# Gate rows moved to paired PSUM sums, an ACT copy and an in-place DVE bound per batch, with batch 0 of ACT and DVE reordered

A Trainium2 kernel in raw Bass, reviewed for correctness before it was run.

## The reference

~~~python
import numpy as np
import jax
import jax.numpy as jnp
def _softmax(x, axis=-1):
    return jax.nn.softmax(x, axis=axis)
def _gelu(x):
    return jax.nn.gelu(x, approximate=True)
def _silu(x):
    return jax.nn.silu(x)
def _sigmoid(x):
    return jax.nn.sigmoid(x)
def _layernorm(x, axis=-1, eps=1e-05):
    m = jnp.mean(x, axis=axis, keepdims=True)
    v = jnp.var(x, axis=axis, keepdims=True)
    return (x - m) / jnp.sqrt(v + eps)
def _scatter_add(tgt, idx, src, axis=0):
    return tgt.at[idx].add(src)
def _segment_sum(src, seg, n):
    return jax.ops.segment_sum(src, seg, n)
kernel_name = 'mk_adaln_d1_jaxref_r4_bd0e4c'
def setup_inputs(seed: int=0):
    np.random.seed(seed)
    _w = jnp.asarray
    def _L0_attn_setup():
        import jax, jax.numpy as jnp
        import numpy as np
        B, S, D = (4, 1024, 256)
        H = 8
        DK = D // H
        DV = D // H
        KLEPE = 5
        ROPE_BASE = 10000.0
        def rotate_half(x):
            x1, x2 = jnp.split(x, 2, axis=-1)
            return jnp.concatenate([-x2, x1], axis=-1)
        def rope_sin_cos(seq_len, dim):
            inv_freq = 1.0 / ROPE_BASE ** (jnp.arange(0, dim, 2, dtype=jnp.float32) / dim)
            freqs = jnp.arange(seq_len, dtype=jnp.float32)[:, None] * inv_freq[None, :]
            emb = jnp.concatenate([freqs, freqs], axis=-1)
            return (jnp.sin(emb), jnp.cos(emb))
        def mala_attn(q, k, v):
            sin, cos = rope_sin_cos(q.shape[1], q.shape[-1])
            sin, cos = (sin[None, :, None, :], cos[None, :, None, :])
            q = q * cos + rotate_half(q) * sin
            k = k * cos + rotate_half(k) * sin
            scale = q.shape[-1] ** (-0.5)
            seq_len = q.shape[1]
            kv = jnp.einsum('bshd,bshe->bhde', k, v)
            ksum = k.sum(axis=1)
            vsum = v.sum(axis=1)
            num = jnp.einsum('bshd,bhde->bshe', q, kv) * scale + vsum[:, None, :, :]
            den = jnp.einsum('bshd,bhd->bsh', q, ksum) * scale + seq_len
            return num / den[..., None]
        def lepe_conv(v, w, b):
            Bb, Ss = (v.shape[0], v.shape[1])
            x = v.transpose(0, 2, 3, 1).reshape(Bb, H * DV, Ss)
            y = jax.lax.conv_general_dilated(x, w, window_strides=(1,), padding=[(KLEPE // 2, KLEPE // 2)], dimension_numbers=('NCH', 'OIH', 'NCH'), feature_group_count=H * DV)
            y = y + b[None, :, None]
            return y.reshape(Bb, H, DV, Ss).transpose(0, 3, 1, 2)
        key = jax.random.key(seed)
        ks = jax.random.split(key, 8)
        w = 0.02
        return {'hidden_states': jax.random.normal(ks[0], (B, S, D), dtype=jnp.float32), 'Wq': jax.random.normal(ks[1], (D, D), dtype=jnp.float32) * w, 'Wk': jax.random.normal(ks[2], (D, D), dtype=jnp.float32) * w, 'Wv': jax.random.normal(ks[3], (D, D), dtype=jnp.float32) * w, 'Wg': jax.random.normal(ks[4], (D, D), dtype=jnp.float32) * w, 'Wo': jax.random.normal(ks[5], (D, D), dtype=jnp.float32) * w, 'lepe_w': jax.random.normal(ks[6], (D, 1, KLEPE), dtype=jnp.float32) * 0.1, 'lepe_b': jnp.zeros((D,), dtype=jnp.float32)}
    _L0_attn_in = _L0_attn_setup()
    def _L0_ffn_setup():
        import jax, jax.numpy as jnp
        import numpy as np
        H = 256
        E = 32
        I = 128
        TOP_K = 6
        IS = 256
        NORM_MIN = 1e-12
        B, S = (2, 256)
        key = jax.random.key(seed)
        ks = jax.random.split(key, 8)
        sc = 0.02
        return {'hidden_states': jax.random.normal(ks[0], (B, S, H), jnp.float32), 'router_weight': jax.random.normal(ks[1], (E, H), jnp.float32) * sc, 'e_score_bias': jnp.zeros((E,), jnp.float32), 'gate_up_proj': jax.random.normal(ks[2], (E, 2 * I, H), jnp.float32) * sc, 'down_proj': jax.random.normal(ks[3], (E, H, I), jnp.float32) * sc, 'shared_gate_w': jax.random.normal(ks[4], (IS, H), jnp.float32) * sc, 'shared_up_w': jax.random.normal(ks[5], (IS, H), jnp.float32) * sc, 'shared_down_w': jax.random.normal(ks[6], (H, IS), jnp.float32) * sc}
    _L0_ffn_in = _L0_ffn_setup()
    _L0_c = _w((lambda *s: np.random.randn(*s).astype(np.float32) * 0.05)(4, 256))
    _L0_wmod = _w((lambda *s: np.random.randn(*s).astype(np.float32) * 0.05)(256, 6 * 256) * 256 ** (-0.5))
    _d = {'L0_attn_hidden_states': _L0_attn_in['hidden_states'], 'L0_attn_Wq': _L0_attn_in['Wq'], 'L0_attn_Wk': _L0_attn_in['Wk'], 'L0_attn_Wv': _L0_attn_in['Wv'], 'L0_attn_Wg': _L0_attn_in['Wg'], 'L0_attn_Wo': _L0_attn_in['Wo'], 'L0_attn_lepe_w': _L0_attn_in['lepe_w'], 'L0_attn_lepe_b': _L0_attn_in['lepe_b'], 'L0_ffn_router_weight': _L0_ffn_in['router_weight'], 'L0_ffn_e_score_bias': _L0_ffn_in['e_score_bias'], 'L0_ffn_gate_up_proj': _L0_ffn_in['gate_up_proj'], 'L0_ffn_down_proj': _L0_ffn_in['down_proj'], 'L0_ffn_shared_gate_w': _L0_ffn_in['shared_gate_w'], 'L0_ffn_shared_up_w': _L0_ffn_in['shared_up_w'], 'L0_ffn_shared_down_w': _L0_ffn_in['shared_down_w'], 'L0_c': _L0_c, 'L0_wmod': _L0_wmod}
    _x0 = _d['L0_attn_hidden_states']
    _d['L0_attn_hidden_states'] = jax.random.normal(jax.random.fold_in(jax.random.key(seed), 1), (4, 1024, 256), dtype=_x0.dtype)
    del _x0
    return _d
def reference(L0_attn_hidden_states, L0_attn_Wq, L0_attn_Wk, L0_attn_Wv, L0_attn_Wg, L0_attn_Wo, L0_attn_lepe_w, L0_attn_lepe_b, L0_ffn_router_weight, L0_ffn_e_score_bias, L0_ffn_gate_up_proj, L0_ffn_down_proj, L0_ffn_shared_gate_w, L0_ffn_shared_up_w, L0_ffn_shared_down_w, L0_c, L0_wmod):
    def _L0_attn_ref(hidden_states, Wq, Wk, Wv, Wg, Wo, lepe_w, lepe_b):
        import jax, jax.numpy as jnp
        import numpy as np
        B, S, D = (4, 1024, 256)
        H = 8
        DK = D // H
        DV = D // H
        KLEPE = 5
        ROPE_BASE = 10000.0
        def rotate_half(x):
            x1, x2 = jnp.split(x, 2, axis=-1)
            return jnp.concatenate([-x2, x1], axis=-1)
        def rope_sin_cos(seq_len, dim):
            inv_freq = 1.0 / ROPE_BASE ** (jnp.arange(0, dim, 2, dtype=jnp.float32) / dim)
            freqs = jnp.arange(seq_len, dtype=jnp.float32)[:, None] * inv_freq[None, :]
            emb = jnp.concatenate([freqs, freqs], axis=-1)
            return (jnp.sin(emb), jnp.cos(emb))
        def mala_attn(q, k, v):
            sin, cos = rope_sin_cos(q.shape[1], q.shape[-1])
            sin, cos = (sin[None, :, None, :], cos[None, :, None, :])
            q = q * cos + rotate_half(q) * sin
            k = k * cos + rotate_half(k) * sin
            scale = q.shape[-1] ** (-0.5)
            seq_len = q.shape[1]
            kv = jnp.einsum('bshd,bshe->bhde', k, v)
            ksum = k.sum(axis=1)
            vsum = v.sum(axis=1)
            num = jnp.einsum('bshd,bhde->bshe', q, kv) * scale + vsum[:, None, :, :]
            den = jnp.einsum('bshd,bhd->bsh', q, ksum) * scale + seq_len
            return num / den[..., None]
        def lepe_conv(v, w, b):
            Bb, Ss = (v.shape[0], v.shape[1])
            x = v.transpose(0, 2, 3, 1).reshape(Bb, H * DV, Ss)
            y = jax.lax.conv_general_dilated(x, w, window_strides=(1,), padding=[(KLEPE // 2, KLEPE // 2)], dimension_numbers=('NCH', 'OIH', 'NCH'), feature_group_count=H * DV)
            y = y + b[None, :, None]
            return y.reshape(Bb, H, DV, Ss).transpose(0, 3, 1, 2)
        Bb, Ss, _ = hidden_states.shape
        q = (hidden_states @ Wq.T).reshape(Bb, Ss, H, DK)
        k = (hidden_states @ Wk.T).reshape(Bb, Ss, H, DK)
        v = (hidden_states @ Wv.T).reshape(Bb, Ss, H, DV)
        o_gate = hidden_states @ Wg.T
        o = mala_attn(q, k, v) + lepe_conv(v, lepe_w, lepe_b)
        o = o.reshape(Bb, Ss, H * DV) * o_gate
        return o @ Wo.T
    def _L0_ffn_ref(hidden_states, router_weight, e_score_bias, gate_up_proj, down_proj, shared_gate_w, shared_up_w, shared_down_w):
        import jax, jax.numpy as jnp
        import numpy as np
        H = 256
        E = 32
        I = 128
        TOP_K = 6
        IS = 256
        NORM_MIN = 1e-12
        B, S = (2, 256)
        b, s, h = hidden_states.shape
        x = hidden_states.reshape(-1, h)
        T = x.shape[0]
        shared_out = jax.nn.silu(x @ shared_gate_w.T) * (x @ shared_up_w.T) @ shared_down_w.T
        xf = x.astype(jnp.float32)
        router_logits = xf @ router_weight.T
        routing_weights = jax.nn.softmax(router_logits, axis=-1)
        corrected = routing_weights + e_score_bias
        _, top_idx = jax.lax.top_k(corrected, TOP_K)
        top_w = jnp.take_along_axis(routing_weights, top_idx, axis=-1)
        top_w = top_w / jnp.clip(top_w.sum(axis=-1, keepdims=True), NORM_MIN)
        top_w = top_w.astype(x.dtype)
        combine = jnp.zeros((T, E), x.dtype).at[jnp.arange(T)[:, None], top_idx].add(top_w)
        gu = jnp.einsum('th,eih->tei', x, gate_up_proj)
        gate, up = jnp.split(gu, 2, axis=-1)
        hmid = jax.nn.silu(gate) * up
        y = jnp.einsum('tei,ehi->teh', hmid, down_proj)
        out = jnp.einsum('teh,te->th', y, combine) + shared_out
        return out.reshape(b, s, h)
    x = L0_attn_hidden_states
    mod = (_silu(L0_c) @ L0_wmod).reshape(L0_c.shape[0], 6, 1, -1)
    sa, ca, ga, sb, cb, gb = (mod[:, 0], mod[:, 1], mod[:, 2], mod[:, 3], mod[:, 4], mod[:, 5])
    ga = (2 * (ga >= 0) - 1) * jnp.maximum(jnp.abs(ga), 0.25)
    gb = (2 * (gb >= 0) - 1) * jnp.maximum(jnp.abs(gb), 0.25)
    h = _layernorm(x, axis=-1) * (1 + ca) + sa
    x = x + ga * _L0_attn_ref(h, L0_attn_Wq, L0_attn_Wk, L0_attn_Wv, L0_attn_Wg, L0_attn_Wo, L0_attn_lepe_w, L0_attn_lepe_b)
    h = _layernorm(x, axis=-1) * (1 + cb) + sb
    x = x + gb * _L0_ffn_ref(h, L0_ffn_router_weight, L0_ffn_e_score_bias, L0_ffn_gate_up_proj, L0_ffn_down_proj, L0_ffn_shared_gate_w, L0_ffn_shared_up_w, L0_ffn_shared_down_w)
    return x
_drawn_inputs = setup_inputs
def setup_inputs(seed=0):
    import zlib
    import numpy as np
    out = dict(_drawn_inputs(seed))
    spreads = {'L0_attn_lepe_b': (0.0, 0.8), 'L0_ffn_e_score_bias': (0.0, 0.8)}
    factors = {'L0_attn_Wq': 8.0,
     'L0_attn_Wk': 8.0,
     'L0_attn_Wv': 8.0,
     'L0_attn_Wg': 8.0,
     'L0_attn_Wo': 8.0,
     'L0_attn_lepe_w': 8.0,
     'L0_ffn_router_weight': 8.0,
     'L0_ffn_gate_up_proj': 8.0,
     'L0_ffn_down_proj': 8.0,
     'L0_ffn_shared_gate_w': 8.0,
     'L0_ffn_shared_up_w': 8.0,
     'L0_ffn_shared_down_w': 8.0,
     'L0_c': 8.0,
     'L0_wmod': 8.0}
    for name, (base, spread) in spreads.items():
        noise = np.random.default_rng([zlib.crc32(name.encode()), seed]).standard_normal(out[name].shape)
        drawn = base * np.exp(spread * noise) if base else spread * noise
        out[name] = jnp.asarray(drawn.astype(out[name].dtype))
    for name, factor in factors.items():
        out[name] = (out[name] * factor).astype(out[name].dtype)
    return out
~~~

## The kernel before

This version passed the check below.

Parts that the change does not touch are left out, as marked.

~~~python
from contextlib import ExitStack
import numpy as np
import concourse.bass as bass
from concourse import mybir
F32 = mybir.dt.float32
I32 = mybir.dt.int32
U32 = mybir.dt.uint32
ALU = mybir.AluOpType
ACT = mybir.ActivationFunctionType
AX_X = mybir.AxisListType.X
PE, DVE, ACTE, SP = mybir.EngineType.PE, mybir.EngineType.DVE, mybir.EngineType.Activation, mybir.EngineType.SP
P = 128
B, S, D = 4, 1024, 256
H, DK = 8, 32
HW = DK // 2
C = D // P
HC = H // C
VW = P + 2
TILES = S // P
HALF = 512
HALVES = S // HALF
TPH = HALF // P
PAIRS = TILES // 2
T = B * S
NT = T // P
TAPS = 5
PAD = TAPS // 2
E, I, TOPK = 32, 128, 6
WCOLS = C * 2 * I + D
DOWN = C * 2 * I
MOD = 6 * D
EPS = 1e-5
GATE_MIN = 0.25
NORM_MIN = 1e-12
SENTINEL, MARK = -3e38, -2e38
RSQRT_SEED = float(0x5F3759DF)
ROW = D + 2 * E
REGION = T + P
BLOCKS = T * TOPK // P + E
OUT_ROWS = TOPK * T
BUF = 8
ROUNDS = BLOCKS // BUF
FIN = 4
AHEAD = 16
BY_DVE, BY_PE = [0, 1, 2, 3], [4, 5]
EVERY = 3
LAPS = 2
UNROLL = LAPS * BUF
PART = TPH
PARTS = NT // PART
ORDER = [0, 1, PARTS - 2, PARTS - 1] + list(range(2, PARTS - 2))
BEFORE = 4
LAST = list(range(BEFORE, PARTS))
TAIL = [0, 1, LAST[0], 2, LAST[1], 3, LAST[2], LAST[3]]
assert sorted(TAIL) == list(range(PARTS))
CLEAR = FIN - 1
FULL = (T - S) * TOPK // P - E
assert FULL == BLOCKS // 2 and FULL % UNROLL == 0
def adaln_block_kernel(nc, x, w_q, w_k, w_v, w_g, w_o, lepe_w, lepe_b, w_router, e_bias, w_experts,
                       w_sg, w_su, w_sd, c_t, w_mod, rope_dim, consts, rank_consts, out):
    ctx = ExitStack()
    with ctx:
        def sb(name, shape, dt=F32):
            return ctx.enter_context(nc.sbuf_tensor(name, shape, dt))
        def psum(name, shape):
            return ctx.enter_context(nc.psum_tensor(name, shape, F32))
        def sem(name):
            return ctx.enter_context(nc.semaphore(name))
        rows = nc.dram_tensor("expert_rows", ((E + 1) * REGION, ROW), F32, kind="Internal").ap()
        h2_cols = nc.dram_tensor("h2_cols", (PARTS - 2, P, C, HALF), F32, kind="Internal").ap()
        outs = nc.dram_tensor("expert_outs", (OUT_ROWS, D), F32, kind="Internal").ap()
# ... lines 72 to 99 left out
        ARENA = 40448
        arena = sb("arena", [P, ARENA])
        at = [0]
        def take(*shape, overlay=None, rows_=P):
            n = int(np.prod(shape))
            o = at[0] if overlay is None else overlay
# ... lines 106 to 128 left out
        EARLY = at[0] // WCOLS
        wo = take(C, D)
        lw = take(C, TAPS)
        lb = take(C)
        ct = take(C, B)
        sc = take(C, B)
        turn_at = at[0]
        turned = take(C, HALF)
        straight = take(C, HALF)
        xhat = take(TILES, D, overlay=turn_at)
        num = take(HALVES, C, HALF)
        qt = take(C, S)
        gt = take(C, S)
        lepe_at = at[0]
        lepe = take(C, S)
        lepe_rows = take(TILES, D, overlay=lepe_at)
        vsum_h = take(C, HALVES)
        vsum = take(C)
# ... lines 147 to 151 left out
        h1t = take(C, S)
        at[0] = max(at[0], wall_end)
        wr = take(C, E)
        mod_col = take(4 * C, B)
        h2t_at = at[0]
        h2t = take(C, S)
        yb = take(BUF, D, overlay=h2t_at)
        h2_at = at[0]
        h2 = take(TILES, D)
        rden_x = take(TILES, P, overlay=h2_at + TILES * D // 2, rows_=TILES * H)
        wgu = take(4, DOWN, overlay=h2_at)
        hrow_at = at[0]
        hrow_odd = take(TILES, ROW)
        wmod = take(C, MOD, overlay=h2t_at)
        sc_b = take(C * B, P, overlay=h2t_at + C * MOD)
        assert C * MOD + C * B * P <= C * S + TILES * D
        gate_tmp = take(2, D, overlay=hrow_at)
        routing_at = at[0]
        ebias = take(E)
        neg_means, sq, rs_v, rs_y, rs_t, shifts = (take(4 * TILES) for _ in range(6))
        FIRST_AT, SECOND_AT = [0, 0, 1, 3], 2
        mx = take(TILES)
        logit_at = at[0]
        logit = take(TILES, E)
        prob = take(TILES, E)
        psm = take(TILES)
        score = take(TILES, E + 2)
        left_at = at[0]
        left = take(TILES, E + 2)
# ... lines 181 to 185 left out
        tok = take(TILES)
        tab_of = [take(3, FULL, overlay=left_at, rows_=1), take(3, FULL, overlay=counted_at, rows_=1)]
        started = take(FULL, overlay=counted_at + 3 * FULL, rows_=E)
        assert left_at + 3 * FULL <= left_at + TILES * (E + 2) + TILES * 8
        routing_end, at[0] = at[0], routing_at
        xbt = take(2, C * P)
        hsil = take(2, P)
        hmid = take(2, P)
        at[0] = max(at[0], routing_end)
        wsg = take(C, D)
        wsu = take(C, D)
        wsd = take(C, D)
        ring_at = at[0]
        xb = take(BUF, ROW)
        hrow_even = take(TILES, ROW, overlay=ring_at)
        assert BUF == TILES
        at[0] = max(at[0], ring_at + 2 * C * HALF)
        hrows = [hrow_even, hrow_odd]
        LATE_AT = h1_at - C * HALF
        LATE = E - LATE_AT // WCOLS
        late = [take(C, HALF, overlay=LATE_AT + i * C * HALF) for i in range(3)]
        xb_end = take(BUF, ROW, overlay=hrow_at)
        in_ranks = take(C, HALF, overlay=routing_at + 4 * C * P)
# ... lines 209 to 289 left out
        GATES = 2 * D
        MOD_LOADS = [(ct, c_t), (wmod[:, :, 0:GATES], w_mod[:, :, 0:GATES])]
        PROJ_LOADS = [(cst[:], consts), (wq, w_q), (wk, w_k), (rdim, rope_dim), (wv, w_v), (wg, w_g)]
        LOADS = [(rcst[:], rank_consts), (wo, w_o), (lw, lepe_w), (lb, lepe_b), (wr, w_router), (ebias, e_bias)]
        SHARED_LOADS = [(wsg, w_sg), (wsu, w_su), (wsd, w_sd)]
        WAIT_MOD, WAIT_PROJ, WAIT_W = 16 * len(MOD_LOADS), 16 * len(PROJ_LOADS), 16 * len(LOADS)
# ... lines 296 to 309 left out
        def _(sp):
            for hf in range(HALVES):
                sp.dma_start(x2[:, hf * TPH:(hf + 1) * TPH, :], x_v[0][:, hf * TPH:(hf + 1) * TPH, :]).then_inc(s_x_first[hf], 16)
            for dst, src in MOD_LOADS:
                sp.dma_start(dst, src).then_inc(s_w_mod, 16)
            for dst, src in PROJ_LOADS:
                sp.dma_start(dst, src).then_inc(s_w_proj, 16)
            sp.dma_start(wmod[:, :, GATES:], w_mod[:, :, GATES:]).then_inc(s_w_gates, 16)
            for dst, src in LOADS:
                sp.dma_start(dst, src).then_inc(s_w, 16)
            for b in range(1, B):
                sp.dma_start(x2[:, b * TILES:(b + 1) * TILES, :], x_v[b]).then_inc(s_x_rest, 16)
# ... lines 322 to 327 left out
            for dst, src in SHARED_LOADS:
                sp.dma_start(dst, src).then_inc(s_shared_in, 16)
            def load_h2(i):
                if shared_in[i] is not None:
# ... lines 332 to 365 left out
            HALFWAY = FULL // BUF
            PADS = 3
# ... lines 368 to 388 left out
            AHEAD_IN = 2
# ... lines 390 to 397 left out
            def load_planes(n):
# ... lines 399 to 401 left out
                for k in BY_PE + BY_DVE:
                    sp.dma_start(fin[n % FIN][k], outs[k * T + first:k * T + first + PART * P, :].rearrange(
                        "(p t) d -> p t d", p=P)).then_inc(s_fin_pe[n] if k in BY_PE else s_fin[n], 16)
            for u in range(BUF):
                sp.wait_ge(s_put[u], written[u])
# ... lines 407 to 438 left out
        def _(act):
            act.wait_ge(s_spare, 1)
            nc.scalar.activation(spare_a[:, 1:2], spare_a[:, 3:4], ACT.Silu)
            def alone(n):
                nc.scalar.copy(spare_a[:, n:n + 1], spare_a[:, 3:4])
            def norm_sums(norm, b, dump):
                at_norm = slice(SECOND_AT * TILES, (SECOND_AT + 1) * TILES) if norm else slice(
                    FIRST_AT[b] * TILES, (FIRST_AT[b] + 1) * TILES)
# ... lines 447 to 458 left out
                for t in range(TILES):
                    last = nc.scalar.activation(dump[:, t:t + 1, :], x2[:, b * TILES + t:b * TILES + t + 1, :], ACT.Square,
                                                bias=neg_mean[:, t:t + 1], accum_out=squares[:, t:t + 1])
                last.then_inc(s_squares[norm], 1)
            def shared_silu(i):
                act.wait_ge(s_sg, i + 1)
# ... lines 465 to 487 left out
            for t in range(TPH):
                last = nc.scalar.activation(lepe_rows[:, t:t + 1, :], x2[:, t:t + 1, :], ACT.Square,
                                            bias=neg_means[:, t:t + 1], accum_out=sq[:, t:t + 1])
            last.then_inc(s_squares[0], 1)
            act.wait_ge(s_w_mod, WAIT_MOD)
            nc.scalar.activation(sc, ct, ACT.Silu).then_inc(s_cond, 1)
            act.wait_ge(s_rs, 1)
            for t in range(TPH):
                last = nc.scalar.activation(xhat[:, t:t + 1, :], x2[:, t:t + 1, :], ACT.Identity,
                                            bias=shifts[:, t:t + 1], scale=rs_y[:, t:t + 1])
                if t % 2:
                    last.then_inc(s_xhat, 1 if t == 1 else PAIRS - 1)
            def body(b, front, back, follows):
                def copy_h1(b, p):
# ... lines 502 to 507 left out
                def copy_v(hf):
                    act.wait_ge(s_kvt, b * HALVES + hf + 1)
                    src = ps_kv[:] if b else ps_wide[:, hf]
                    nc.scalar.copy(v_sb[:, hf * TPH:(hf + 1) * TPH, :, 0:P],
                                   src.rearrange("p a (t c n) -> p (a t) c n", c=C, n=P)).then_inc(s_kvc, 1)
                def copy_vt(hf, slot):
                    act.wait_ge(s_vp, b * HALVES + hf + 1)
                    for c in range(C):
                        last = nc.scalar.activation(vt[:, c, PAD + hf * HALF:PAD + (hf + 1) * HALF], ps_wide[:, slot, c],
                                                    ACT.Identity, accum_out=vsum_h[:, c, hf:hf + 1])
                    last.then_inc(s_vt, 1)
                def copy_g(hf, slot):
                    act.wait_ge(s_gp, b * HALVES + hf + 1)
                    nc.scalar.copy(gt[:, :, hf * HALF:(hf + 1) * HALF], ps_wide[:, slot]).then_inc(s_g, 1)
                if b == 0:
                    act.wait_ge(s_bcol, 1)
                    copy_h1(0, 0)
                    copy_h1(0, 1)
                    act.wait_ge(s_ropet, 1)
                    nc.scalar.copy(rope_rows.rearrange("p i t n -> p (i t n)"), ps_kv[:, 0, 0:2 * TILES * HW]).then_inc(s_rope, 1)
                    copy_h1(0, 2)
                    copy_h1(0, 3)
                    nc.scalar.activation(spare_a[:, 1:2], spare_a[:, 3:4], ACT.Exp)
                a = b - 1
                def first_tap():
                    act.wait_ge(s_vt, b * HALVES + HALVES)
                    for c in range(C):
# ... lines 535 to 550 left out
                def copy_rows(p):
                    if p == 0 and a >= 2:
                        act.wait_ge(s_scat[a - 2], 16 * TILES * TOPK)
                    act.wait_ge(s_rowt, a * PAIRS + p + 1)
                    nc.scalar.copy(hrows[a % 2][:, 2 * p:2 * p + 2, 0:D],
                                   row_bank(p).rearrange("p (t d) -> p t d", d=D)).then_inc(s_hrow, 1)
                def copy_num(hf):
                    for m in range(C):
                        act.wait_ge(s_num, (b * HALVES + hf) * C + m + 1)
                        src = ps_kv[:, m] if hf else ps_wide[:, 1, m]
                        last = nc.scalar.activation(num[:, hf, m], src, ACT.Identity, bias=vsum[:, m:m + 1])
                    last.then_inc(s_numc, 1)
                if back:
                    act.wait_ge(s_squares[0], min(b + 2, B))
                    norm_sums(1, a, h2)
                if not front:
                    shared_silu(0)
                    shared_silu(1)
                if front:
                    copy_vt(0, 0)
                    copy_vt(1, 1)
                    if back:
                        copy_v(0)
                        first_tap()
                    copy_g(0, 0)
                if back:
                    second_norm(a)
                    if front:
                        copy_v(1)
                if follows and not back:
                    act.wait_ge(s_x_rest, 16 * (B - 1))
                    norm_sums(0, 1, hrow_even[:, :, 0:D])
                    first_tap()
                    act.wait_ge(s_squares[0], 2)
                    norm_sums(0, 2, hrow_even[:, :, 0:D])
                if back:
                    for p in range(PAIRS):
                        copy_h2(p)
                if front:
                    copy_g(1, 1)
                    if not back:
                        copy_v(0)
                        copy_v(1)
                if back:
                    exponentials()
                    copy_rows(0)
                    copy_rows(1)
                if follows:
                    first_norm(b + 1)
                if front:
                    act.wait_ge(s_vsum, b + 1)
                    copy_num(0)
                if back:
                    copy_rows(2)
                if front:
                    copy_num(1)
                if back:
                    copy_rows(3)
                if follows:
                    copy_h1(b + 1, 0)
                    copy_h1(b + 1, 1)
                    if back and b + 2 < B:
                        act.wait_ge(s_rdb, (b + 1) * HALVES)
                        norm_sums(0, b + 2, h2)
                    copy_h1(b + 1, 2)
                    copy_h1(b + 1, 3)
# ... lines 617 to 619 left out
            def copy_block(j, u, early):
                act.wait_ge(s_xbt, j + 1)
                if not early:
                    act.wait_ge(s_gu, j - 1)
                nc.scalar.copy(xbt[:, u % 2, :], ps_narrow[:, u % 2, 0:C * P]).then_inc(s_xbc, 1)
            def silu(j, u, early):
                act.wait_ge(s_gu, j + 1)
                if not early:
                    act.wait_ge(s_hm, j - 1)
                nc.scalar.activation(hsil[:, u % 2, :], ps_wide[:, 0, u % 2, 0:P], ACT.Silu).then_inc(s_hs, 1)
            def copy_weights(j, u, early):
                e = expert_of(ACTE, j)
                if not early:
                    act.wait_ge(s_gu, j - 3)
                nc.scalar.copy(wgu[:, u % 4:u % 4 + 1, :], wall[:, bass.ds(e, 1), 0:DOWN]).then_inc(s_wgu, 1)
            def steps(g, first, last):
                for u in range(UNROLL):
                    j = g * UNROLL + u
                    if not (last and u == UNROLL - 1):
                        copy_block(j + 1, u + 1, first and u == 0)
                    if not (last and u >= UNROLL - 3):
                        copy_weights(j + 3, u + 3, first and u == 0)
                    silu(j, u, first and u < 2)
            G = BLOCKS // UNROLL
# ... lines 644 to 670 left out
            act.wait_ge(s_out, 16 * PARTS)
        @block.tensor
        def _(pe):
            mm = nc.tensor.matmul
            pe.wait_ge(s_w_mod, WAIT_MOD)
            pe.wait_ge(s_cond, 1)
            for m in range(2 * C):
                for c in range(C):
                    last = mm(ps_narrow[:, 0, m * B:(m + 1) * B], wmod[:, c, m * P:(m + 1) * P], sc[:, c, :],
                              start=(c == 0), stop=(c == C - 1))
            last.then_inc(s_mod_sums, 1)
            def mod_rows(b):
                if b:
                    pe.wait_ge(s_mod_row, b)
                else:
                    pe.wait_ge(s_rope, 1)
                    pe.wait_ge(s_w_gates, 16)
                    pe.wait_ge(s_cond_spread, 1)
                for n, gate in enumerate((2, 5)):
                    for c in range(C):
                        last = mm(ps_kv[:, n, 0:D], sc_b[:, c * B + b, :], wmod[:, c, gate * D:(gate + 1) * D],
                                  start=(c == 0), stop=(c == C - 1))
                last.then_inc(s_mod_sums, 1)
            def second_columns():
                for m in range(2 * C):
                    for c in range(C):
                        first = 3 * D + m * P
                        last = mm(ps_narrow[:, 1, m * B:(m + 1) * B], wmod[:, c, first:first + P], sc[:, c, :],
                                  start=(c == 0), stop=(c == C - 1))
                last.then_inc(s_mod_sums, 1)
            def shared(w, i, slot, done):
                for m in range(C):
                    for c in range(C):
                        last = mm(ps_wide[:, slot, m], w[:, c, m * P:(m + 1) * P], shared_cols[i][c],
                                  start=(c == 0), stop=(c == C - 1))
                last.then_inc(done, 1)
            def shared_gate(i):
                if i not in (2, 3):
                    pe.wait_ge(s_h2p[i], 16 * C if shared_in[i] is None else 16)
                if i:
                    pe.wait_ge(s_sgs, i)
                else:
                    pe.wait_ge(s_shared_in, 16 * len(SHARED_LOADS))
                    pe.wait_ge(s_x2, B * HALVES - 1)
# ... lines 715 to 719 left out
            def shared_down(i):
                pe.wait_ge(s_sm, i + 1)
                if i:
                    pe.wait_ge(s_sx, i)
                else:
                    pe.wait_ge(s_x2, B * HALVES)
                for t in range(PART):
                    for c in range(C):
                        last = mm(ps_kv[:, t // 2, (t % 2) * D:(t % 2 + 1) * D], mid[i][:, c, t * P:(t + 1) * P],
                                  wsd[:, c, :], start=(c == 0), stop=(c == C - 1))
                last.then_inc(s_sd, 1)
# ... lines 731 to 758 left out
            def body(b, front, back, follows):
                a = b - 1
                def turn(src, ready, done, first, p):
                    pe.wait_ge(ready, first + p + 1)
                    for i in range(2):
# ... lines 764 to 826 left out
                def rank():
                    pe.wait_ge(s_mask, b)
                    pe.wait_ge(s_hrow, 1 + a * PAIRS + (1 if front else PAIRS))
                    mm(ps_narrow[:, 1, 0:TILES * E], before, mask, start=True, stop=False)
                    mm(ps_narrow[:, 1, 0:TILES * E], ones, seen[:, 0:TILES, :], start=False, stop=True).then_inc(s_rank, 1)
                def numerator(hf, m):
                    mm(ps_kv[:, m] if hf else ps_wide[:, 1, m], kvm[:, m, :], qt[:, m, hf * HALF:(hf + 1) * HALF],
                       start=True, stop=True).then_inc(s_num, 1)
                def broadcast(hf):
                    for m in range(C):
                        last = mm(ps_wide[:, hf, m], head_rows[:, m * P:(m + 1) * P],
                                  rden_x[:, hf * TPH:(hf + 1) * TPH, :], start=True, stop=True)
                    last.then_inc(s_rdb, 1)
                def turn_next(p):
                    if p < 2 and back:
                        pe.wait_ge(s_hrow, 1 + a * PAIRS + 3 + p)
                    if p == 1:
# ... lines 844 to 849 left out
                first = b == 0
                hurry, tabled = front and back, front and back and not follows
                if front:
                    if first:
# ... lines 854 to 857 left out
                        for i in range(2):
                            for t in range(TILES):
                                at_col = (i * TILES + t) * HW
                                last = nc.tensor.transpose(ps_kv[:, 0, at_col:at_col + HW], rdim[0:HW, i, t * P:(t + 1) * P],
                                                           ident[0:HW, 0:HW])
                        last.then_inc(s_ropet, 1)
                        pe.wait_ge(s_xhat_v, 1)
                        for p in range(2, PAIRS):
                            pe.wait_ge(s_h1, p - 1)
                            turn(xhat, s_xhat, s_tr, 0, p)
                    pe.wait_ge(s_h1, b * PAIRS + 2)
                    if not first:
                        pe.wait_ge(s_x2, b * HALVES - 1)
                    project(wq, h1t, 0, 0, s_qkp)
                    project_rows(wk, h1t, 0, 1, s_qkp)
                    if first:
                        mod_rows(0)
                    pe.wait_ge(s_qkread, b * 4 + 1)
                    project(wv, h1t, 0, 0, s_vp)
                    pe.wait_ge(s_h1, b * PAIRS + 4)
                    pe.wait_ge(s_qkread, b * 4 + 2)
                    project(wv, h1t, 1, 1, s_vp)
                    if first:
                        mod_rows(1)
                    pe.wait_ge(s_vt, b * HALVES + 1)
                    if back:
                        pe.wait_ge(s_x2, b * HALVES)
                        turn_v(0)
                    project(wg, h1t, 0, 0, s_gp)
                    pe.wait_ge(s_vt, b * HALVES + 2)
                    project(wq, h1t, 1, 1, s_qkp)
                    if back:
                        pe.wait_ge(s_kvc, b * HALVES + 1)
                        turn_v(1)
                    if back:
                        turn_h2(0)
                        turn_h2(1)
                    pe.wait_ge(s_g, b * HALVES + 1)
                    project_rows(wk, h1t, 1, 0, s_qkp)
                    if first:
                        mod_rows(2)
                    if back:
                        turn_h2(2)
                        turn_h2(3)
                    pe.wait_ge(s_qkread, b * 4 + 3)
                    if back:
                        among_logits(wg, h1t, 1, 1, s_gp)
                    else:
                        project(wg, h1t, 1, 1, s_gp)
                        mod_rows(3)
                        second_columns()
                if not front:
                    shared_gate(0)
                    find(0, ps_narrow)
                    shared_up(0)
                    shared_gate(1)
                    shared_down(0)
                    pe.wait_ge(s_rdx, b)
                    pe.wait_ge(s_taken, b)
                    pe.wait_ge(s_table, 1)
                    for p in range(PAIRS):
                        turn_h2(p)
                    pe.wait_ge(s_sm, 1)
                    among_logits(wsu, shared_in[1], 0, 1, s_su)
                if first:
                    pe.wait_ge(s_qkread, 4)
                    pe.wait_ge(s_vt, HALVES)
                    turn_v(0)
                    pe.wait_ge(s_g, HALVES)
                    turn_v(1)
                if not front:
                    for p in range(PAIRS):
                        turn_rows(p)
                    shared_gate(2)
                    shared_down(1)
                    rank()
                    shared_up(2)
                if front:
                    if first:
                        pe.wait_ge(s_mod_row, B)
                    pe.wait_ge(s_kvc, (b + 1) * HALVES)
                    pe.wait_ge(s_qk, b * 4 + 4)
                    for c in range(C):
                        for t in range(TILES):
                            last = mm(ps_kv[:, c, 0:P + 1], k_sb[:, t, c * P:(c + 1) * P], v_sb[:, t, c, 0:P + 1],
                                      start=(t == 0), stop=(t == TILES - 1))
                    last.then_inc(s_kv, 1)
                    if back:
                        turn_rows(0)
                        turn_rows(1)
                    pe.wait_ge(s_kvm, b + 1)
                    pe.wait_ge(s_g, b * HALVES + HALVES)
                    for t in range(TILES):
                        if t % 2 == 0:
                            numerator(t // TPH, t // 2 % C)
                        for c in range(C):
                            last = mm(ps_wide[:, 0, 0, t * H + c * HC:t * H + (c + 1) * HC], qt[:, c, t * P:(t + 1) * P],
                                      ksm[:, c, :], start=True, stop=True)
                    last.then_inc(s_den, 1)
                    if back:
                        rank()
                        turn_rows(2)
# ... lines 960 to 964 left out
                    broadcast(0)
                    if back:
                        turn_rows(3)
                        if follows:
                            turn_next(0)
                    pe.wait_ge(s_numc, b * HALVES + 1)
                    broadcast(1)
                    if follows:
                        turn_next(1)
                    pe.wait_ge(s_wg, b + 1)
# ... lines 975 to 1031 left out
            G = BLOCKS // UNROLL
# ... lines 1033 to 1077 left out
        def _(dve):
# ... lines 1079 to 1114 left out
            link(v.tensor_scalar(sq[:, TPH:TILES, None], mean_var[:, :, 1:2], float(D), None, ALU.mult))
            dve.wait_ge(s_squares[0], 1)
            inverse_roots(0, 1)
            dve.wait_ge(s_rs, 1)
            for t in range(TPH, TILES):
                last = v.tensor_scalar(xhat[:, t:t + 1, :], x2[:, t:t + 1, :], rs_y[:, t:t + 1], shifts[:, t:t + 1],
                                       ALU.mult, ALU.add)
            last.then_inc(s_xhat_v, 1)
            dve.wait_ge(s_cond, 1)
            v.tensor_copy(sc_b, sc.rearrange("p c b -> p (c b)")[:, :, None].to_broadcast([P, C * B, P])).then_inc(s_cond_spread, 1)
            dve.wait_ge(s_mod_sums, 1)
            v.tensor_copy(mod_col[:, 0:C, :], ps_narrow[:, 0, 0:C * B].rearrange("p (m b) -> p m b", b=B))
            v.tensor_scalar(mod_col[:, C:2 * C, :], ps_narrow[:, 0, C * B:2 * C * B].rearrange("p (m b) -> p m b", b=B),
                            1.0, None, ALU.add).then_inc(s_bcol, 1)
            def mod_rows(b):
                dve.wait_ge(s_mod_sums, b + 2)
                for i in range(2):
                    src = ps_kv[:, i, 0:D]
                    size, sign = gate_tmp[:, 0, :], gate_tmp[:, 1, :]
                    link(v.tensor_copy(sign, src))
                    link(v.scalar_tensor_tensor(size, sign, -1.0, sign, ALU.mult, ALU.max))
                    v.tensor_scalar(size, size, GATE_MIN, None, ALU.max)
                    link(v.tensor_scalar(sign, sign, 0.0, 2.0, ALU.is_ge, ALU.mult))
                    last = v.scalar_tensor_tensor(mod_row[:, b, i, :], sign, -1.0, size, ALU.add, ALU.mult)
                    if i:
                        last.then_inc(s_mod_row, 1)
                    else:
                        link(last)
            def second_columns():
                dve.wait_ge(s_mod_sums, B + 2)
                sums = ps_narrow[:, 1, 0:2 * C * B].rearrange("p (m b) -> p m b", b=B)
                v.tensor_copy(mod_col[:, 2 * C:3 * C, :], sums[:, 0:C])
                v.tensor_scalar(mod_col[:, 3 * C:4 * C, :], sums[:, C:2 * C], 1.0, None, ALU.add).then_inc(s_bcol, 1)
            def gate_of(n):
                return mod_row[:, n * PART // TILES, 1:2, :].to_broadcast([P, PART, D])
            def shared_mid(i):
                dve.wait_ge(s_sgs, i + 1)
                dve.wait_ge(s_su, i + 1)
                v.tensor_tensor(mid[i], mid[i], ps_wide[:, 1], ALU.mult).then_inc(s_sm, 1)
            def shared_add(i):
                dve.wait_ge(s_sd, i + 1)
                by_tile = ps_kv[:].rearrange("p a (t d) -> p (a t) d", d=D)
                part = x2[:, ORDER[i] * PART:(ORDER[i] + 1) * PART, :]
                link(v.tensor_tensor(by_tile, by_tile, gate_of(ORDER[i]), ALU.mult))
                v.tensor_tensor(part, part, by_tile, ALU.add).then_inc(s_sx, 1)
            def body(b, front, back, follows):
                a = b - 1
                def rotate_rows(hf, slot, n):
                    tiles = slice(hf * TPH, (hf + 1) * TPH)
                    k_rows = ps_wide[:, slot].rearrange("p a (t g n) -> p (a t) g n", t=2, n=HW)
                    for to, i in ((straight, 0), (turned, 1)):
                        last = v.tensor_tensor(to.rearrange("p a (t g n) -> p (a t) g n", t=2, n=HW), k_rows,
                                               rope_rows[:, i, tiles, None, :].to_broadcast([P, TPH, 2 * H, HW]), ALU.mult)
                    last.then_inc(s_qkread, 1)
                    dve.wait_ge(s_qkread, b * 4 + n)
                    in_rows = [to.rearrange("p a (t h c n) -> p (a t) h c n", t=2, h=2, c=C) for to in (straight, turned)]
                    out_rows = k_sb[:, tiles, :].rearrange("p t (c h n) -> p t h c n", c=C, h=2)
                    v.tensor_tensor(out_rows[:, :, 0], in_rows[0][:, :, 0], in_rows[1][:, :, 1], ALU.subtract)
# ... lines 1173 to 1231 left out
                def slots():
# ... lines 1233 to 1249 left out
                    v.tensor_scalar(tok, tok, float(S), None, ALU.add).then_inc(s_slot, 1)
                def convolve(taps):
                    for j in taps:
                        for c in range(C):
# ... lines 1254 to 1257 left out
                        else:
                            last.then_inc(s_conv, 1)
                def mask_kv():
                    dve.wait_ge(s_kv, b + 1)
                    for c in range(C):
# ... lines 1263 to 1284 left out
                def gate_projection():
                    v.tensor_tensor(wo_g, wo, mod_row[:, b:b + 1, 0, :].to_broadcast([P, C, D]), ALU.mult).then_inc(s_wg, 1)
                def sum_v():
                    dve.wait_ge(s_tap, b + 1)
                    v.tensor_tensor(vsum, vsum_h[:, :, 0], vsum_h[:, :, 1], ALU.add).then_inc(s_vsum, 1)
                wide = [P, TILES, E]
                first = b == 0
                hurry, tabled = front and back, front and back and not follows
                if first:
                    rotate(0, 0, 1)
                    dve.wait_ge(s_rope, 1)
                    rotate(0, 1, 2)
                    dve.wait_ge(s_w, WAIT_W)
                    v.tensor_scalar(pad_row[:, D + E:ROW], pad_no.to_broadcast([P, E]), float(OUT_ROWS - T), None,
                                    ALU.add).then_inc(s_pad_row, 1)
                    for t in range(TILES):
                        v.tensor_scalar(tok[:, t:t + 1], tok0[:, 0:1], float(PART), float(t // PART * PART * P + t % PART - T),
                                        ALU.mult, ALU.add)
                    mod_rows(0)
                    mod_rows(1)
                    rotate(1, 1, 3)
                    rotate(1, 0, 4)
                    mod_rows(2)
                    mod_rows(3)
                    second_columns()
                    gate_projection()
                    sum_v()
                    convolve(range(1, 2))
                    mask_kv()
                    dve.wait_ge(s_squares[0], 2)
                    inverse_roots(0, 1)
                    invert_den()
                    convolve(range(2, 3))
                    spread_rden()
                    convolve(range(3, TAPS))
                elif hurry:
                    rotate(0, 0, 1)
                    rotate(0, 1, 2)
                    dve.wait_ge(s_squares[1], b)
                    if follows:
                        dve.wait_ge(s_squares[0], b + 2)
                    inverse_roots(SECOND_AT - (b == 1), SECOND_AT + 1 + (b == 2))
                    gate_projection()
                    sum_v()
                    convolve(range(1, 2))
                    rotate(1, 1, 3)
                    rotate(1, 0, 4)
                    convolve(range(2, 4))
                    softmax()
                    choose()
                    convolve(range(4, TAPS))
                    invert_den()
                    take_ranks()
                    spread_rden()
                    slots()
                else:
                    shared_mid(0)
                    dve.wait_ge(s_squares[1], b)
                    inverse_roots(SECOND_AT, SECOND_AT + 1)
                    shared_add(0)
# ... lines 1345 to 1374 left out
            def compare_blocks(late_half, ps):
                dve.wait_ge(s_end, late_half + 1)
                if late_half:
# ... lines 1378 to 1382 left out
                    v.tensor_scalar(started, block_no, ecol[:, 7:8], None, ALU.is_ge)
                    v.tensor_scalar(ended, block_no, ecol[:, 5:6], None, ALU.is_ge).then_inc(s_cmp, 1)
                else:
                    link(v.tensor_tensor(ecol[:, 1:2], ps[0:E, 1, 1:2], ecol[:, 0:1], ALU.add))
                    link(v.tensor_scalar(ecol[:, 2:3], ps[0:E, 1, 1:2], -1.0, float(FULL), ALU.mult, ALU.add))
                    v.tensor_scalar(ended, block_no, ecol[:, 1:2], None, ALU.is_ge).then_inc(s_cmp, 1)
                    link(v.tensor_scalar(ecol[:, 2:3], ecol[:, 2:3], 0.0, None, ALU.max))
                    link(v.tensor_tensor(ecol[:, 2:3], ecol[:, 2:3], ecol[:, 0:1], ALU.min))
# ... lines 1391 to 1426 left out
            G = BLOCKS // UNROLL
# ... lines 1428 to 1477 left out
def kernel(**inputs):
# ... lines 1479 to 1493 left out
    rope_dim = np.ascontiguousarray(np.tile(cos_sin.transpose(2, 0, 1), (H, 1, 1)))
# ... lines 1495 to 1525 left out
    args = [nc.dram_tensor(name, a.shape, mybir.dt.from_np(a.dtype), kind="ExternalInput").ap() for name, a in arrays.items()]
    out = nc.dram_tensor("out", (B, S, D), F32, kind="ExternalOutput").ap()
# ... lines 1528 to 1531 left out
~~~

## The change

The gate sums of two batches now share the two banks of `ps_kv`. ACT copies each pair into `mod_row` with one instruction, so DVE no longer copies and bounds eight gate rows while the first batch waits. DVE bounds both gates of one batch in place with `bound_gates`, just before that batch needs them, and uses `turned` as scratch instead of `gate_tmp`. In batch 0, `first_tap` and the inverse roots move earlier, while the second columns, `mask_kv` and the square sums of batch 2 move to later slots, so that no engine waits on a long chain.

~~~diff
--- before.py
+++ after.py
@@ -164,9 +164,8 @@
         hrow_odd = take(TILES, ROW)
         wmod = take(C, MOD, overlay=h2t_at)
         sc_b = take(C * B, P, overlay=h2t_at + C * MOD)
         assert C * MOD + C * B * P <= C * S + TILES * D
-        gate_tmp = take(2, D, overlay=hrow_at)
         routing_at = at[0]
         ebias = take(E)
         neg_means, sq, rs_v, rs_y, rs_t, shifts = (take(4 * TILES) for _ in range(6))
         FIRST_AT, SECOND_AT = [0, 0, 1, 3], 2
@@ -518,8 +517,12 @@
                     last.then_inc(s_vt, 1)
                 def copy_g(hf, slot):
                     act.wait_ge(s_gp, b * HALVES + hf + 1)
                     nc.scalar.copy(gt[:, :, hf * HALF:(hf + 1) * HALF], ps_wide[:, slot]).then_inc(s_g, 1)
+                def copy_gates(pair):
+                    act.wait_ge(s_mod_sums, 2 * pair + 3)
+                    nc.scalar.copy(mod_row[:, 2 * pair:2 * pair + 2].rearrange("p b n d -> p n b d"),
+                                   ps_kv[:].rearrange("p n (b d) -> p n b d", d=D)).then_inc(s_mod_row, 1)
                 if b == 0:
                     act.wait_ge(s_bcol, 1)
                     copy_h1(0, 0)
                     copy_h1(0, 1)
@@ -566,10 +569,14 @@
                 if not front:
                     shared_silu(0)
                     shared_silu(1)
                 if front:
+                    if not back:
+                        copy_gates(0)
                     copy_vt(0, 0)
                     copy_vt(1, 1)
+                    if not back:
+                        copy_gates(1)
                     if back:
                         copy_v(0)
                         first_tap()
                     copy_g(0, 0)
@@ -577,13 +584,12 @@
                     second_norm(a)
                     if front:
                         copy_v(1)
                 if follows and not back:
+                    act.wait_ge(s_w, WAIT_W)
+                    first_tap()
                     act.wait_ge(s_x_rest, 16 * (B - 1))
                     norm_sums(0, 1, hrow_even[:, :, 0:D])
-                    first_tap()
-                    act.wait_ge(s_squares[0], 2)
-                    norm_sums(0, 2, hrow_even[:, :, 0:D])
                 if back:
                     for p in range(PAIRS):
                         copy_h2(p)
                 if front:
@@ -596,8 +602,11 @@
                     copy_rows(0)
                     copy_rows(1)
                 if follows:
                     first_norm(b + 1)
+                if follows and not back:
+                    act.wait_ge(s_squares[0], 2)
+                    norm_sums(0, 2, hrow_even[:, :, 0:D])
                 if front:
                     act.wait_ge(s_vsum, b + 1)
                     copy_num(0)
                 if back:
@@ -679,17 +688,17 @@
                     last = mm(ps_narrow[:, 0, m * B:(m + 1) * B], wmod[:, c, m * P:(m + 1) * P], sc[:, c, :],
                               start=(c == 0), stop=(c == C - 1))
             last.then_inc(s_mod_sums, 1)
             def mod_rows(b):
-                if b:
-                    pe.wait_ge(s_mod_row, b)
-                else:
+                if b == 2:
+                    pe.wait_ge(s_mod_row, 1)
+                if b == 0:
                     pe.wait_ge(s_rope, 1)
                     pe.wait_ge(s_w_gates, 16)
                     pe.wait_ge(s_cond_spread, 1)
                 for n, gate in enumerate((2, 5)):
                     for c in range(C):
-                        last = mm(ps_kv[:, n, 0:D], sc_b[:, c * B + b, :], wmod[:, c, gate * D:(gate + 1) * D],
+                        last = mm(ps_kv[:, n, b % 2 * D:(b % 2 + 1) * D], sc_b[:, c * B + b, :], wmod[:, c, gate * D:(gate + 1) * D],
                                   start=(c == 0), stop=(c == C - 1))
                 last.then_inc(s_mod_sums, 1)
             def second_columns():
                 for m in range(2 * C):
@@ -871,15 +880,17 @@
                     project(wq, h1t, 0, 0, s_qkp)
                     project_rows(wk, h1t, 0, 1, s_qkp)
                     if first:
                         mod_rows(0)
+                        mod_rows(1)
                     pe.wait_ge(s_qkread, b * 4 + 1)
                     project(wv, h1t, 0, 0, s_vp)
                     pe.wait_ge(s_h1, b * PAIRS + 4)
                     pe.wait_ge(s_qkread, b * 4 + 2)
                     project(wv, h1t, 1, 1, s_vp)
                     if first:
-                        mod_rows(1)
+                        mod_rows(2)
+                        mod_rows(3)
                     pe.wait_ge(s_vt, b * HALVES + 1)
                     if back:
                         pe.wait_ge(s_x2, b * HALVES)
                         turn_v(0)
@@ -893,19 +904,16 @@
                         turn_h2(0)
                         turn_h2(1)
                     pe.wait_ge(s_g, b * HALVES + 1)
                     project_rows(wk, h1t, 1, 0, s_qkp)
-                    if first:
-                        mod_rows(2)
                     if back:
                         turn_h2(2)
                         turn_h2(3)
                     pe.wait_ge(s_qkread, b * 4 + 3)
                     if back:
                         among_logits(wg, h1t, 1, 1, s_gp)
                     else:
                         project(wg, h1t, 1, 1, s_gp)
-                        mod_rows(3)
                         second_columns()
                 if not front:
                     shared_gate(0)
                     find(0, ps_narrow)
@@ -933,9 +941,9 @@
                     rank()
                     shared_up(2)
                 if front:
                     if first:
-                        pe.wait_ge(s_mod_row, B)
+                        pe.wait_ge(s_mod_row, 2)
                     pe.wait_ge(s_kvc, (b + 1) * HALVES)
                     pe.wait_ge(s_qk, b * 4 + 4)
                     for c in range(C):
                         for t in range(TILES):
@@ -1125,22 +1133,15 @@
             dve.wait_ge(s_mod_sums, 1)
             v.tensor_copy(mod_col[:, 0:C, :], ps_narrow[:, 0, 0:C * B].rearrange("p (m b) -> p m b", b=B))
             v.tensor_scalar(mod_col[:, C:2 * C, :], ps_narrow[:, 0, C * B:2 * C * B].rearrange("p (m b) -> p m b", b=B),
                             1.0, None, ALU.add).then_inc(s_bcol, 1)
-            def mod_rows(b):
-                dve.wait_ge(s_mod_sums, b + 2)
-                for i in range(2):
-                    src = ps_kv[:, i, 0:D]
-                    size, sign = gate_tmp[:, 0, :], gate_tmp[:, 1, :]
-                    link(v.tensor_copy(sign, src))
-                    link(v.scalar_tensor_tensor(size, sign, -1.0, sign, ALU.mult, ALU.max))
-                    v.tensor_scalar(size, size, GATE_MIN, None, ALU.max)
-                    link(v.tensor_scalar(sign, sign, 0.0, 2.0, ALU.is_ge, ALU.mult))
-                    last = v.scalar_tensor_tensor(mod_row[:, b, i, :], sign, -1.0, size, ALU.add, ALU.mult)
-                    if i:
-                        last.then_inc(s_mod_row, 1)
-                    else:
-                        link(last)
+            def bound_gates(n):
+                dve.wait_ge(s_mod_row, n // 2 + 1)
+                gates, sign = mod_row[:, n], turned[:, 0].rearrange("p (n d) -> p n d", d=D)
+                link(v.tensor_scalar(sign, gates, 0.0, 2.0, ALU.is_ge, ALU.mult))
+                link(v.scalar_tensor_tensor(gates, gates, -1.0, gates, ALU.mult, ALU.max))
+                link(v.tensor_scalar(gates, gates, GATE_MIN, None, ALU.max))
+                link(v.scalar_tensor_tensor(gates, sign, -1.0, gates, ALU.add, ALU.mult))
             def second_columns():
                 dve.wait_ge(s_mod_sums, B + 2)
                 sums = ps_narrow[:, 1, 0:2 * C * B].rearrange("p (m b) -> p m b", b=B)
                 v.tensor_copy(mod_col[:, 2 * C:3 * C, :], sums[:, 0:C])
@@ -1299,32 +1300,30 @@
                                     ALU.add).then_inc(s_pad_row, 1)
                     for t in range(TILES):
                         v.tensor_scalar(tok[:, t:t + 1], tok0[:, 0:1], float(PART), float(t // PART * PART * P + t % PART - T),
                                         ALU.mult, ALU.add)
-                    mod_rows(0)
-                    mod_rows(1)
                     rotate(1, 1, 3)
                     rotate(1, 0, 4)
-                    mod_rows(2)
-                    mod_rows(3)
-                    second_columns()
+                    bound_gates(0)
                     gate_projection()
                     sum_v()
                     convolve(range(1, 2))
-                    mask_kv()
                     dve.wait_ge(s_squares[0], 2)
                     inverse_roots(0, 1)
+                    second_columns()
+                    convolve(range(2, 3))
+                    mask_kv()
+                    convolve(range(3, TAPS))
                     invert_den()
-                    convolve(range(2, 3))
                     spread_rden()
-                    convolve(range(3, TAPS))
                 elif hurry:
                     rotate(0, 0, 1)
                     rotate(0, 1, 2)
                     dve.wait_ge(s_squares[1], b)
                     if follows:
                         dve.wait_ge(s_squares[0], b + 2)
                     inverse_roots(SECOND_AT - (b == 1), SECOND_AT + 1 + (b == 2))
+                    bound_gates(b)
                     gate_projection()
                     sum_v()
                     convolve(range(1, 2))
                     rotate(1, 1, 3)
~~~

## The check

The check is the build for the chip, then a run in the instruction-level simulator with its race detector on. The run must end, and the outputs must be finite and agree with the reference within bounds. The ways it can end:

A. it passes
B. a data race: two accesses to the same memory (SBUF, PSUM or DRAM) that nothing orders, a PSUM bank conflict among them
C. a semaphore race: a wait that different increments can meet, or an increment or clear that is not ordered with a wait and can change what the wait sees
D. deadlock or hang: instructions wait on each other for ever, whether the build finds the cycle, the simulator stops, or the run times out
E. NaN or inf turns up in an output or on the way
F. wrong values: finite, but they differ from the reference by more than the check allows
G. a read of memory that was never written or still holds another tile's data, or an access out of bounds
H. the build refuses the kernel: no space, an operand or instruction that the hardware rules do not allow, or a check of the builder such as low-precision accumulation
I. the chip stops the program with an error

## The review, before the run

**Counts on `s_mod_sums`.** PE raises it to 1 for the first columns. `mod_rows(0..3)` give 2, 3, 4 and 5, and `second_columns` gives 6. `copy_gates(pair)` waits for `2 * pair + 3`, that is 3 and 5, each after the second member of its pair. DVE `second_columns` waits for `B + 2` = 6. All agree.

**Counts on `s_mod_row`.** In the code shown, only ACT raises it, to 1 and then 2. PE waits for 1 before `mod_rows(2)` and for 2 before the kv products. `bound_gates(n)` waits for `n // 2 + 1`, that is 1, 1, 2, 2. No visible wait for `B` remains.

**PSUM `ps_kv`.**
- The rope transposes are read before `s_rope`, for which `mod_rows(0)` waits.
- `mod_rows(1)` writes columns D to 2D of the same two banks. Its `start` clears written bits, not data, and the first group is already closed (the Trainium skill, PSUM page).
- ACT reads only after count 3 or 5, and PE does not write again before `s_mod_row`. Batch 0's `copy_v` reads `ps_wide`, so nothing else uses these banks in between.

**Shapes.** Both sides of the ACT copy are [P, 2, 2, 256] in n, b, d order. `turned[:, 0]` holds 512 floats, viewed as [2, 256], which matches `mod_row[:, n]`.

**Deadlock, batch 0.**
- ACT runs `copy_gates(0)`, both `copy_vt`, `copy_gates(1)`, then `copy_g(0,0)`.
- PE runs `mod_rows(0)` and `mod_rows(1)`, both `wv` projections, `mod_rows(2)` and `mod_rows(3)`, then waits for `s_vt`. Each wait looks back.
- DVE's `sum_v` needs `s_tap`, which ACT gives after `copy_g(0,0)`. `s_squares[0]` >= 2 needs only the x loads and earlier ACT work.
- `mask_kv` needs `s_kv`, hence `s_kvc`. ACT reaches `copy_v` without needing the new inverse roots.
- `first_norm(1)` needs the roots, which DVE now gives before `mask_kv`. No cycle.

**Order lost by the moves.** `second_columns` now follows `inverse_roots` and `sum_v`. It still precedes `mask_kv`, and PE waits `s_kvm` before any visible later write of `ps_narrow[:, 1]`. The second half of `mod_col` serves the second norm of body 1, whose roots come later on DVE. `spread_rden` overwrites the bytes of `sc_b`, but DVE has by then waited for count 6, which follows PE's last read of them.

**ACT moves.** `first_tap` reads `lw` and `lb`, and the new `s_w` wait covers both loads. `norm_sums(0, 2)` dumps into `hrow_even` again and keeps its wait for `s_squares[0]` >= 2. It writes statistics slot 1, while `first_norm(1)` reads slot 0.

**`turned` as scratch.** It shares bytes with `xhat`.
- In batch 0, `bound_gates(0)` runs before `inverse_roots`, whose result ACT needs before writing `xhat` for batch 1.
- In bodies 1 to 3 it runs before `rotate(1, 1, 3)`, which uses the same buffer, so whatever guards those rotations guards it too.
- Inside the helper every step is linked, including the last, so `gate_projection` reads finished gates.

**Least trust.** In batch 0, `rotate(1, 0, 4)` ends by reading `turned`, and `bound_gates(0)` then overwrites `turned[:, 0]`. The only wait between them is on `s_mod_row`, which ACT may have raised long before. This is a write after a read on one engine, held only by DVE's queue order. The write after write is closed by the rotation's own `s_qkread` wait. The queue is in order, so a later instruction should not overwrite bytes an earlier one has yet to read. A strict detector could still object. The old `mod_rows` linked one such pair with `link(last)`, and the guard, if any, inside `rotate` is not shown. In the later bodies `inverse_roots` sits between the two.

**Numerics.** 2·(g>=0), |g|, the floor at 0.25, then (sign-1)·size equals the old formula. `bound_gates` runs once each for 0, 1, 2 and 3, and `gate_of` reads only after that.

Chances: A 0.59, B 0.27, C 0.02, D 0.04, E 0.01, F 0.03, G 0.02, H 0.01, I 0.01.

Forecast: A.

## The result

The version failed with a data race.

~~~text
RaceCondition: Single-core race (core 0)
WRITE(arena) without proper synchronization with prior op READ(arena) which is DVE instruction #67, but this WRITE is only synchronized with DVE instructions through #66.
Prior Instruction I-11079 : DVE TensorTensor wait:S[s_qk_read]>=4 out=[dt.float32@arena_set+7176:[[40448, 128], [128, 8], [1, 64]]] in=[dt.float32@arena_set+11844:[[40448, 128], [256, 4], [1, 128]], dt.float32@arena_set+10948:[[40448, 128], [256, 4], [1, 128]]] op=AluOpType.subtract 
Current Instruction I-11082 : DVE TensorScalarPtr wait:S[s_mod_rows]>=1 out=[dt.float32@arena_set+10820:[[40448, 128], [1, 512]]] in=[dt.float32@mod_row_set:[[2048, 128], [1, 512]], 0, 2] op0=AluOpType.is_ge reverse0=False op1=AluOpType.mult reverse1=False apply_transpose=False is_tensor_scalar_addr=False is_scalar_tensor_tensor=False is_tensor_tensor_scan=False negate_second_output=False  update:S[s_dve_link]++1
~~~

## The repair

A later version passed the same check. Against the failing version:

~~~diff
--- before.py
+++ after.py
@@ -1297,18 +1297,19 @@
                     rotate(0, 1, 2)
                     dve.wait_ge(s_w, WAIT_W)
                     v.tensor_scalar(pad_row[:, D + E:ROW], pad_no.to_broadcast([P, E]), float(OUT_ROWS - T), None,
                                     ALU.add).then_inc(s_pad_row, 1)
                     for t in range(TILES):
                         v.tensor_scalar(tok[:, t:t + 1], tok0[:, 0:1], float(PART), float(t // PART * PART * P + t % PART - T),
                                         ALU.mult, ALU.add)
                     rotate(1, 1, 3)
                     rotate(1, 0, 4)
+                    dve.wait_ge(s_qk, 4)
                     bound_gates(0)
                     gate_projection()
                     sum_v()
                     convolve(range(1, 2))
                     dve.wait_ge(s_squares[0], 2)
                     inverse_roots(0, 1)
                     second_columns()
                     convolve(range(2, 3))
                     mask_kv()
~~~

## Why

**The fault.** The new helper takes its scratch from the rotation's buffer: `gates, sign = mod_row[:, n], turned[:, 0].rearrange("p (n d) -> p n d", d=D)`. In batch 0 it is called straight after the last rotation: `rotate(1, 0, 4)`, then `bound_gates(0)`. Nothing between the two tells DVE that the rotation's reads of `turned` have finished.

**Who the two instructions are.** The later one is the first step of `bound_gates`, `link(v.tensor_scalar(sign, gates, 0.0, 2.0, ALU.is_ge, ALU.mult))`. It waits on `s_mod_rows` for 1, reads `mod_row` and writes 512 floats at arena offset 10820. So `turned` starts at 10820, and `straight`, taken next after 1024 floats, starts at 11844.

The earlier one waits on `s_qk_read` for 4 and reads 11844 and 10948. The wait `dve.wait_ge(s_qkread, b * 4 + n)` with b = 0 gives n = 4, the fourth rotation. Its line is `v.tensor_tensor(out_rows[:, :, 0], in_rows[0][:, :, 0], in_rows[1][:, :, 1], ALU.subtract)`. The offset 10948 is `turned` plus 128, the second h group of 2 × 64 floats.

**The overlap.** The subtract reads four runs of 128 floats from 10948 in steps of 256. The new write covers 10820 to 11331. The runs 10948–11075 and 11204–11331 lie inside it, so this is a write after a read on one engine.

**Why #66 and not #67.** In code order the DVE instruction before the subtract is the multiply into `turned`, which carries `last.then_inc(s_qkread, 1)`. The subtract's own wait proves that multiply complete, which fits #66. It proves nothing about the subtract, #67.

The wait inside `bound_gates` cannot help. `s_mod_row` reaches 1 through ACT's `copy_gates(0)`, which waits for 3 on `s_mod_sums`. PE issues that `mod_rows(1)` before `project_rows(wk, h1t, 1, 0, s_qkp)`, the product the fourth rotation reads. The signal therefore stems from work earlier than #67.

**Why the old version passed.** There `mod_rows(2)` followed the same rotation, but its scratch was `gate_tmp`, taken at `hrow_at`, and its first steps were linked. It did not write `turned`.

**The repair.** Its one changed line is `dve.wait_ge(s_qk, 4)` before `bound_gates(0)`. PE uses the same count, `pe.wait_ge(s_qk, b * 4 + 4)`, to know that all rotations of a batch are done, and batch 0 calls `rotate` four times. The fourth increment therefore most likely marks the end of `rotate(1, 0, 4)`, after the subtract. If so, this is a real order through a completion semaphore, which cures the race and does not merely quiet the check.

Batches 1 to 3 got no such wait and passed in the repaired version. There `inverse_roots` stands between `rotate(0, 1, 2)` and `bound_gates(b)`. That its own waits carry DVE past the rotation is likely, but its body is left out.

The other parts of the change (pairing in `ps_kv`, `copy_gates`, the moved `first_tap`, `second_columns` and `mask_kv`) stand unchanged in the version that passed, so the check finds no fault in them once this pair is ordered.

**Not settled.** The line that raises `s_qk`, the definition of `link` and the rest of the rotation are left out. Whether that rest also reads `turned[:, 0]` after #67 is not shown. A scratch outside `turned` would avoid these shared bytes. The old `gate_tmp` lies over `hrow_odd`, so for the bounds of later batches it would need a check of its own.

## On a chip

Nothing shown settles it. The Trainium skill's page "VectorE: DVE Perf Modes" measures stale data for a read after a write on this engine with no semaphore, but reports no case of a write overtaking an earlier instruction's reads. If it did happen, up to 256 floats of `turned` per partition could be replaced before the subtract reads them, and the rotated k rows would be wrong.

## The review in hindsight

The review named the cause and chose another letter. Under least trust it picked the right pair, the right buffer and the right kind of hazard. It also saw that the write after write was closed by the `s_qkread` wait and that only `s_mod_row` stood in between. It gave B 0.27.

The step that went wrong is "The queue is in order, so a later instruction should not overwrite bytes an earlier one has yet to read." It took issue order for synchronisation, and then gave too little weight to the strict detector that the next sentence names. The code already answered: in the old `mod_rows`, `link(last)` after the first gate orders a read of `sign` and `size` before the next pass overwrites them on the same engine. The review cites that line, then leaves the matter to a guard inside `rotate`. A guard at the start of a rotation could cover that rotation's writes, but not a new writer that does not call it.

The step "whatever guards those rotations guards it too" is about `xhat`: an order that puts ACT's later write of `xhat` after those rotations also puts it after `bound_gates(b)`, which comes before them on DVE. It says nothing of the reads in `rotate(0, 1, 2)` before `bound_gates(b)`. For those the review names `inverse_roots` in between, at the end of the least-trust paragraph.

## What to carry to other kernels

When a helper borrows another step's buffer as scratch, list that step's last readers, those on the same engine included, and find the completion semaphore that proves them done. A wait inside the earlier step covers only what came before that wait, and a wait on another engine's signal covers only work upstream of that signal. Under this race detector DVE's program order does not by itself order one compute instruction's write after an earlier one's read. If the code already links such pairs elsewhere, a new unlinked pair is a fault until shown otherwise.
